# Finer split of the last row tile's products, and one landing semaphore per gathered neighbour row in the top-4 graph kernel

A Trainium2 kernel in raw Bass, reviewed for correctness before it was run.

## The reference

~~~python
import numpy as np
import jax
import jax.numpy as jnp
def _softmax(x, axis=-1):
    return jax.nn.softmax(x, axis=axis)
def _gelu(x):
    return jax.nn.gelu(x, approximate=True)
def _silu(x):
    return jax.nn.silu(x)
def _sigmoid(x):
    return jax.nn.sigmoid(x)
def _layernorm(x, axis=-1, eps=1e-05):
    m = jnp.mean(x, axis=axis, keepdims=True)
    v = jnp.var(x, axis=axis, keepdims=True)
    return (x - m) / jnp.sqrt(v + eps)
def _scatter_add(tgt, idx, src, axis=0):
    return tgt.at[idx].add(src)
def _segment_sum(src, seg, n):
    return jax.ops.segment_sum(src, seg, n)
kernel_name = 'mk_adj_resnorm_d1_adj_r2_c4870f'
def setup_inputs(seed: int=0):
    np.random.seed(seed)
    _w = jnp.asarray
    def _rec_inputs():
        import jax
        import jax.numpy as jnp
        _gk = jax.random.key(seed)
        x = -0.001547 + 1.001 * jax.random.normal(jax.random.fold_in(_gk, 1), (1354, 64), jnp.float32)
        _w = (1.0 + jnp.arange(1354, dtype=jnp.float32)) ** (-0.5)
        _w = _w / _w.mean()
        _pij = jnp.clip(0.0118168 * _w[:, None] * _w[None, :], 0.0, 1.0)
        _a = jax.random.uniform(jax.random.fold_in(_gk, 2), (1354, 1354)) < _pij
        _a = jnp.logical_or(_a, jnp.eye(1354, dtype=bool))
        _af = _a.astype(jnp.float32)
        _af = _af * jax.random.uniform(jax.random.fold_in(_gk, 3), (1354, 1354), jnp.float32, 0.05, 1)
        adj = _af
        return (x, adj)
    x, adj = _rec_inputs()
    def _L0_gnn_setup():
        import jax, jax.numpy as jnp
        import numpy as np
        def _laplacian(A):
            d = jnp.sum(A, axis=-1)
            dinv = 1.0 / jnp.sqrt(d)
            return A * dinv[:, None] * dinv[None, :]
        def _poly(A, theta):
            t = jax.nn.sigmoid(theta)
            N = A.shape[-1]
            P = jnp.eye(N, dtype=A.dtype)
            seg = P
            for i in range(theta.shape[0]):
                seg = seg @ A
                P = P + seg * t[i]
            return P
        key = jax.random.key(seed)
        k1, k2, k3, k4 = jax.random.split(key, 4)
        N, DIN, DOUT, K_CHEB = (2048, 64, 64, 2)
        return {'x': jax.random.normal(k1, (N, DIN), dtype=jnp.float32), 'A': jax.random.uniform(k2, (N, N), dtype=jnp.float32), 'theta': jax.random.normal(k3, (K_CHEB,), dtype=jnp.float32), 'W': jax.random.normal(k4, (DOUT, DIN), dtype=jnp.float32) / np.float32(np.sqrt(DIN)), 'b': jnp.zeros((DOUT,), dtype=jnp.float32), 'k': 4}
    _L0_gnn_all = _L0_gnn_setup()
    _L0_gnn_in = {k: v for k, v in _L0_gnn_all.items() if k in ('theta', 'W', 'b')}
    del _L0_gnn_all
    return {'x': x, 'adj': adj, 'L0_gnn_theta': _L0_gnn_in['theta'], 'L0_gnn_W': _L0_gnn_in['W'], 'L0_gnn_b': _L0_gnn_in['b']}
def reference(x, adj, L0_gnn_theta, L0_gnn_W, L0_gnn_b):
    import jax
    import jax.numpy as jnp
    def _L0_gnn_ref(x, A, theta, W, b, k):
        import jax, jax.numpy as jnp
        import numpy as np
        def _laplacian(A):
            d = jnp.sum(A, axis=-1)
            dinv = 1.0 / jnp.sqrt(d)
            return A * dinv[:, None] * dinv[None, :]
        def _poly(A, theta):
            t = jax.nn.sigmoid(theta)
            N = A.shape[-1]
            P = jnp.eye(N, dtype=A.dtype)
            seg = P
            for i in range(theta.shape[0]):
                seg = seg @ A
                P = P + seg * t[i]
            return P
        S = _laplacian(A)
        S = _poly(S, theta)
        S = _laplacian(S)
        rank = jnp.argsort(jnp.argsort(-S, axis=-1), axis=-1)
        mask = jnp.where(rank < k, jnp.float32(1.0), jnp.float32(0.0))
        S = S * mask
        x = S @ x
        return x @ W.T + b
    x = _layernorm(x + _L0_gnn_ref(x, adj, L0_gnn_theta, L0_gnn_W, L0_gnn_b, 4), axis=-1)
    return x
_drawn_inputs = setup_inputs
def setup_inputs(seed=0):
    import zlib
    import numpy as np
    out = dict(_drawn_inputs(seed))
    spreads = {'L0_gnn_b': (0.0, 0.1)}
    factors = {'L0_gnn_theta': 64.0}
    for name, (base, spread) in spreads.items():
        noise = np.random.default_rng([zlib.crc32(name.encode()), seed]).standard_normal(out[name].shape)
        drawn = base * np.exp(spread * noise) if base else spread * noise
        out[name] = jnp.asarray(drawn.astype(out[name].dtype))
    for name, factor in factors.items():
        out[name] = (out[name] * factor).astype(out[name].dtype)
    return out
~~~

## The kernel before

This version passed the check below.

~~~python
import concourse.bass as bass
from concourse import mybir
from concourse.alu_op_type import AluOpType as ALU
from contextlib import ExitStack
def build_poly_top4_gnn(nc, x, x_t, adj, theta, w_t, b, out):
    fp32, fp16, bf16, u32 = mybir.dt.float32, mybir.dt.float16, mybir.dt.bfloat16, mybir.dt.uint32
    ACT = mybir.ActivationFunctionType
    N, C = x.shape
    P = 128
    T = -(-N // P)
    LAST = N - (T - 1) * P
    K1 = P - LAST
    K2 = 2 * LAST - K1
    BH, BL = T - 1, T + 1
    NL = BL * P
    PITCH = (T - 1) * P + 16 * -(-LAST // 16)
    BANK = 512
    CHUNKS = [(c, min(c + BANK, N)) for c in range(0, N, BANK)]
    S = 2.0 ** 15
    TOPK = 4
    NT = 2
    FILLS = [(0, 0, 8, 0), (0, 8, 16, 0), (1, 0, 8, 2), (1, 8, 16, 2), (0, 16, BH + BL, 3), (1, 16, BH + BL, 4)]
    LAST_CHUNKS = [(0, 2 * BANK, N), (0, 0, BANK), (0, BANK, 2 * BANK - P), (1, 2 * BANK - P, 2 * BANK)]
    HI_BY_VECTOR = [0, 2, 5, 8]
    SLOTS = 3
    EPS = 1e-5
    WARM_UP = 12
    rows = lambda t: P if t < T - 1 else LAST
    ctx = ExitStack()
    with ctx:
        sb = lambda name, shape, dt: ctx.enter_context(nc.sbuf_tensor(name, shape, dt))
        sem = lambda name: ctx.enter_context(nc.semaphore(name))
        A = sb("A", [P, T, N], fp32)
        RH = sb("RH", [P, T, N], fp16)
        RL = sb("RL", [P, T, NL], fp16)
        RT = sb("RT", [P, BH + BL, PITCH], fp16)
        prod = sb("prod", [P, SLOTS, N], fp32)
        row_a = sb("row_a", [P, N], fp32)
        row_b = sb("row_b", [P, N], fp32)
        ident = sb("ident", [P, P], fp16)
        dS = sb("dS", [P, T], fp32)
        rdS = sb("rdS", [P, T], fp32)
        c0 = sb("c0", [P, T], fp32)
        Dp = sb("Dp", [P, 32], fp32)
        Up = sb("Up", [P, 32], fp32)
        Fp = sb("Fp", [P, 32], fp32)
        col_t = sb("col_t", [P, 32], fp32)
        uraw = sb("uraw", [P, T], fp32)
        wraw = sb("wraw", [P, T], fp32)
        rD = sb("rD", [P, T], fp32)
        d2 = sb("d2", [P, T], fp32)
        E = sb("E", [P, T], fp32)
        G = sb("G", [P, T], fp32)
        th = sb("th", [P, 2], fp32)
        t01 = sb("t01", [P, 2], fp32)
        t0s = sb("t0s", [P, 1], fp32)
        t1s = sb("t1s", [P, 1], fp32)
        eps = sb("eps", [P, 1], fp32)
        b_row = sb("b_row", [P, C], fp32)
        top = sb("top", [P, 8], fp32)
        tops = sb("tops", [P, 4, 8], fp32)
        idx = sb("idx", [P, 2, 8], u32)
        wgt = sb("wgt", [P, 2, TOPK], fp32)
        stats = sb("stats", [P, 6], fp32)
        mv = sb("mv", [P, 2, 2], fp32)
        std = sb("std", [P, 2], fp32)
        rstd = sb("rstd", [P, 1], fp32)
        xt_sb = prod[0:C, 0, :]
        y_sb = prod[:, 1, 0:T * C]
        wt_sb = prod[0:C, 2, 0:C]
        z = row_b[:, 0:2 * TOPK * C].rearrange("p (s k c) -> p s k c", s=2, k=TOPK)
        xres = row_b[:, 512:512 + T * C].rearrange("p (t c) -> p t c", t=T)
        o = row_b[:, 512 + T * C:512 + T * C + 2 * C].rearrange("p (s c) -> p s c", s=2)
        acc = ctx.enter_context(nc.psum_tensor("acc", [P, 2, 3 * BANK], fp32))
        tp = ctx.enter_context(nc.psum_tensor("tp", [P, 2, 8 * P], fp16))
        y_acc = tp[:, :, :].rearrange("p s c -> p (s c)").bitcast(fp32)
        y_dram = nc.dram_tensor("y_scratch", (N, C), fp32, kind="Internal").ap()
        col_dram = [nc.dram_tensor(f"col_scratch{n}", (T * P,), fp32, kind="Internal").ap() for n in range(3)]
        adj_landed = [sem(f"adj_landed{t}") for t in range(T)]
        small_landed = sem("small_landed")
        theta_landed = sem("theta_landed")
        b_landed = sem("b_landed")
        xres_landed = sem("xres_landed")
        cleared = sem("cleared")
        ident0 = sem("ident0")
        ident_ready = sem("ident_ready")
        cols_set = sem("cols_set")
        sums_ready = sem("sums_ready")
        rd_ready = sem("rd_ready")
        hi_ready = sem("hi_ready")
        lo_ready = sem("lo_ready")
        t_ready = sem("t_ready")
        t0_ready = sem("t0_ready")
        y_ready = sem("y_ready")
        y_copied = sem("y_copied")
        y_stored = sem("y_stored")
        tp_ready = sem("tp_ready")
        tp_copied = sem("tp_copied")
        rt_landed = [sem(f"rt_landed{t}") for t in range(NT, T)]
        rt_ready = sem("rt_ready")
        mixed_ready = sem("mixed_ready")
        dup_landed = sem("dup_landed")
        hi_own = sem("hi_own")
        uraw_done = sem("uraw_done")
        spare_sqrt = sem("spare_sqrt")
        acc_ready = sem("acc_ready")
        last_chunk = sem("last_chunk")
        prod_ready = sem("prod_ready")
        slot_free = sem("slot_free")
        D_ready = sem("D_ready")
        E_ready = sem("E_ready")
        rd2_ready = sem("rd2_ready")
        colt_ready = sem("colt_ready")
        col_stored = [sem(f"col_stored{n}") for n in range(3)]
        row_landed = [sem(f"row_landed{n}") for n in range(3)]
        row_free = sem("row_free")
        picks_ready = sem("picks_ready")
        z_landed = [sem(f"z_landed{n}") for n in range(2)]
        z_used = sem("z_used")
        mv_ready = sem("mv_ready")
        std_ready = sem("std_ready")
        o_ready = sem("o_ready")
        o_stored = [sem(f"o_stored{n}") for n in range(2)]
        dve_done = sem("dve_done")
        block = ctx.enter_context(nc.Block())
        def hi_of(t):
            if t in HI_BY_VECTOR:
                return hi_own, HI_BY_VECTOR.index(t) + 1
            return hi_ready, len([u for u in range(t + 1) if u not in HI_BY_VECTOR])
        @block.sync
        def _(sp):
            for t in range(T):
                sp.dma_start(A[0:rows(t), t, :], adj[t * P:t * P + rows(t), :]).then_inc(adj_landed[t], 16)
                if t == 3:
                    sp.dma_start(xt_sb, x_t[:, :]).then_inc(small_landed, 16)
                    sp.dma_start(wt_sb, w_t[:, :]).then_inc(small_landed, 16)
            sp.dma_start(th[:, :], theta.partition_broadcast(P)).then_inc(theta_landed, 16)
            sp.dma_start(b_row[:, :], b.partition_broadcast(P)).then_inc(b_landed, 16)
            def transpose_by_dma(i):
                n = P if i < T - 1 else PITCH - (T - 1) * P
                sp.wait_ge(lo_ready, i + 1)
                sp.wait_ge(mixed_ready, i + 1)
                if i == T - 1:
                    sp.wait_ge(dup_landed, 32)
                sp.dma_start_transpose(RT[:, 0:BH, i * P:i * P + n],
                                       RH[0:n, i, 0:BH * P]).then_inc(rt_landed[i - NT], 16)
                sp.dma_start_transpose(RT[:, BH:BH + BL, i * P:i * P + n], RL[0:n, i, :]).then_inc(rt_landed[i - NT], 16)
            def to_every_partition(n, row):
                sp.wait_ge(colt_ready, n + 1)
                for q in range(4):
                    dst = col_dram[n].rearrange("(t q c) -> q t c", q=4, c=32)[q]
                    sp.dma_start(dst, col_t[32 * q:32 * q + T, :]).then_inc(col_stored[n], 16)
                sp.wait_ge(col_stored[n], 64)
                if n == 2:
                    sp.wait_ge(row_free, T)
                sp.dma_start(row[:, :], col_dram[n][0:N].partition_broadcast(P)).then_inc(row_landed[n], 16)
            def transposed(tiles):
                for i in tiles:
                    sp.wait_ge(rt_landed[i - NT], 32)
                    sp.sem_inc(rt_ready, 1)
            for i in range(NT, 6):
                transpose_by_dma(i)
            transposed(range(NT, 5))
            to_every_partition(0, row_a)
            sp.wait_ge(lo_ready, T)
            sp.wait_ge(mixed_ready, T)
            sp.dma_start(RH[LAST:P, T - 1, :], RH[0:K1, T - 1, :]).then_inc(dup_landed, 16)
            sp.dma_start(RL[LAST:K2, T - 1, 0:N], RH[K1:LAST, T - 1, :]).then_inc(dup_landed, 16)
            for i in range(6, 7):
                transpose_by_dma(i)
            transposed(range(5, 7))
            to_every_partition(1, row_b)
            for i in range(7, T):
                transpose_by_dma(i)
            transposed(range(7, T))
            to_every_partition(2, row_a)
            sp.dma_start(xres[:, 0:T - 1, :], x[0:(T - 1) * P, :].rearrange("(t p) c -> p t c", p=P)).then_inc(xres_landed, 16)
            sp.dma_start(xres[0:LAST, T - 1, :], x[(T - 1) * P:N, :]).then_inc(xres_landed, 16)
            for i in range(T):
                sp.wait_ge(o_ready, i + 1)
                sp.dma_start(out[i * P:i * P + rows(i), :], o[0:rows(i), i % 2, :]).then_inc(o_stored[i % 2], 16)
            sp.wait_ge(o_stored[0], 16 * (T - T // 2))
            sp.wait_ge(o_stored[1], 16 * (T // 2))
        @block.gpsimd
        def _(pool):
            nc.gpsimd.memset(ident[:, :], 0.0).then_inc(ident0, 1)
            pool.wait_ge(ident0, 1)
            nc.gpsimd.affine_select(out=ident[:, :], in_=ident[:, :], compare_op=ALU.not_equal, fill=1.0,
                                    base=0, pattern=[[-1, P]], channel_multiplier=1).then_inc(ident_ready, 1)
            nc.gpsimd.memset(RL[:, :, N:NL], 0.0).then_inc(cleared, 1)
            pool.wait_ge(cleared, 1)
            for t in range(T):
                m, c = rows(t), N - LAST
                pool.wait_ge(*hi_of(t))
                nc.gpsimd.tensor_copy(RL[0:m, t, N:N + K1], RH[0:m, t, c:c + K1])
                nc.gpsimd.tensor_copy(RL[0:m, t, N + K1:N + P], RH[0:m, t, c:N])
                nc.gpsimd.tensor_copy(RL[0:m, t, N + P:N + K2 + K1], RH[0:m, t, c + K1:N]).then_inc(mixed_ready, 1)
            pool.wait_ge(y_stored, 32)
            for i in range(T):
                m = rows(i)
                pool.wait_ge(picks_ready, i + 1)
                if i >= 2:
                    pool.wait_ge(z_used, i - 1)
                for k in range(TOPK):
                    pool.indirect_dma_start(z[0:m, i % 2, k, :], None, y_dram[:, :],
                                            bass.IndirectOffsetOnAxis(ap=idx[0:m, i % 2, k:k + 1], axis=0)
                                            ).then_inc(z_landed[i % 2], 16)
        @block.scalar
        def _(act):
            def row_sum(t):
                m = rows(t)
                act.wait_ge(adj_landed[t], 16)
                nc.scalar.activation(RH[0:m, t, :], A[0:m, t, :], ACT.Copy, scale=1.0 / S,
                                     accum_out=dS[0:m, t:t + 1]).then_inc(sums_ready, 1)
            def hi_part(t):
                if t in HI_BY_VECTOR:
                    return
                m = rows(t)
                act.wait_ge(rd_ready, t + 1)
                nc.scalar.activation(RH[0:m, t, :], A[0:m, t, :], ACT.Copy,
                                     scale=rdS[0:m, t:t + 1]).then_inc(hi_ready, 1)
            act.wait_ge(cols_set, 1)
            nc.scalar.activation(std[:, 0:1], rdS[:, 0:1], ACT.Copy)
            row_sum(0)
            row_sum(1)
            hi_part(1)
            for t in range(2, T):
                row_sum(t)
                if t > 2:
                    hi_part(t - 1)
            act.wait_ge(cols_set, 2)
            act.wait_ge(rd_ready, T)
            nc.scalar.activation(Dp[:, 0:T], rdS[:, :], ACT.Sqrt, scale=1.0 / S).then_inc(D_ready, 1)
            hi_part(T - 1)
            act.wait_ge(theta_landed, 16)
            nc.scalar.activation(t01[:, :], th[:, :], ACT.Sigmoid).then_inc(t_ready, 1)
            nc.scalar.activation(std[:, 0:1], eps[:, :], ACT.Sqrt).then_inc(spare_sqrt, 1)
            act.wait_ge(y_ready, 1)
            nc.scalar.activation(y_sb[:, 0:(T - 1) * C], y_acc[:, 0:(T - 1) * C], ACT.Copy).then_inc(y_copied, 1)
            nc.scalar.activation(y_sb[0:LAST, (T - 1) * C:T * C], y_acc[0:LAST, (T - 1) * C:T * C],
                                 ACT.Copy).then_inc(y_copied, 1)
            act.wait_ge(y_copied, 2)
            act.dma_start(y_dram[0:(T - 1) * P, :].rearrange("(t p) c -> p t c", p=P),
                          y_sb[:, 0:(T - 1) * C].rearrange("p (t c) -> p t c", c=C)).then_inc(y_stored, 16)
            act.dma_start(y_dram[(T - 1) * P:N, :],
                          y_sb[0:LAST, (T - 1) * C:T * C]).then_inc(y_stored, 16)
            def take_product(i):
                g, s, m = i % 2, i % SLOTS, rows(i)
                act.wait_ge(acc_ready, i + 1)
                if i < SLOTS:
                    act.wait_ge(y_stored, 32)
                else:
                    act.wait_ge(slot_free, i - SLOTS + 1)
                nc.scalar.activation(prod[0:m, s, :], acc[0:m, g, 0:N], ACT.Copy,
                                     scale=t1s[0:m, :]).then_inc(prod_ready, 1)
            def take_std(i):
                m = rows(i)
                act.wait_ge(mv_ready, i + 1)
                nc.scalar.activation(std[0:m, i % 2:i % 2 + 1], mv[0:m, i % 2, 1:2], ACT.Sqrt,
                                     bias=eps[0:m, :]).then_inc(std_ready, 1)
            act.wait_ge(t0_ready, 1)
            for i in range(SLOTS):
                take_product(i)
            act.wait_ge(rd2_ready, 1)
            nc.scalar.activation(E[:, :], d2[:, :], ACT.Sqrt).then_inc(E_ready, 1)
            act.wait_ge(spare_sqrt, 1)
            take_product(3)
            take_std(0)
            take_product(4)
            take_std(1)
            for i in range(5, T - 1):
                take_std(i - 3)
                take_product(i)
            take_std(T - 4)
            act.wait_ge(slot_free, T - SLOTS)
            for c, (g, a, z_) in enumerate(LAST_CHUNKS):
                act.wait_ge(last_chunk, c + 1)
                nc.scalar.activation(prod[0:LAST, (T - 1) % SLOTS, a:z_], acc[0:LAST, g, a:z_],
                                     ACT.Copy, scale=t1s[0:LAST, :]).then_inc(prod_ready, 1)
                if c < 2:
                    take_std(T - 3 + c)
            take_std(T - 1)
        @block.vector
        def _(dve):
            count = [0]
            def then(ins):
                count[0] += 1
                ins.then_inc(dve_done, 1)
                dve.wait_ge(dve_done, count[0])
            nc.vector.memset(dS[:, :], 1.0)
            nc.vector.memset(uraw[:, :], 1.0)
            nc.vector.memset(wraw[:, :], 1.0)
            nc.vector.memset(rdS[:, :], 1.0).then_inc(cols_set, 1)
            nc.vector.memset(eps[:, :], EPS)
            nc.vector.memset(Up[:, :], 0.0)
            nc.vector.memset(Fp[:, :], 0.0)
            nc.vector.memset(Dp[:, :], 0.0).then_inc(cols_set, 1)
            dve.wait_ge(cols_set, 2)
            def reciprocal_sum(t):
                m = rows(t)
                dve.wait_ge(sums_ready, t + 1)
                nc.vector.reciprocal(rdS[0:m, t:t + 1], dS[0:m, t:t + 1]).then_inc(rd_ready, 1)
            def lo_part(t):
                m = rows(t)
                if t in HI_BY_VECTOR:
                    dve.wait_ge(rd_ready, t + 1)
                    nc.vector.tensor_scalar(RH[0:m, t, :], A[0:m, t, :], rdS[0:m, t:t + 1], None,
                                            ALU.mult).then_inc(hi_own, 1)
                if 0 < t < T - 1:
                    reciprocal_sum(t + 1)
                dve.wait_ge(*hi_of(t))
                nc.vector.scalar_tensor_tensor(out=RL[0:m, t, 0:N], in0=A[0:m, t, :], scalar=rdS[0:m, t:t + 1],
                                               in1=RH[0:m, t, :], op0=ALU.mult, op1=ALU.subtract
                                               ).then_inc(lo_ready, 1)
                if t == 0:
                    reciprocal_sum(1)
            reciprocal_sum(0)
            for t in range(T):
                lo_part(t)
                for f, (i, b0, b1, after) in enumerate(FILLS):
                    if t == after:
                        dve.wait_ge(tp_ready, f + 1)
                        nc.vector.tensor_copy(RT[:, b0:b1, i * P:(i + 1) * P],
                                              tp[:, f % 2, 0:(b1 - b0) * P].rearrange("p (b c) -> p b c", c=P)
                                              ).then_inc(tp_copied, 1)
                if t == T - 2:
                    dve.wait_ge(D_ready, 1)
                    nc.vector.transpose(col_t[:, :], Dp[:, :]).then_inc(colt_ready, 1)
            dve.wait_ge(t_ready, 1)
            nc.vector.tensor_scalar(t1s[:, :], t01[:, 1:2], 1.0 / (S * S), None, ALU.mult).then_inc(t0_ready, 1)
            then(nc.vector.tensor_scalar(t0s[:, :], t01[:, 0:1], 1.0 / S, None, ALU.mult))
            nc.vector.tensor_scalar(c0[:, :], rdS[:, :], t0s[:, :], None, ALU.mult)
            nc.vector.reciprocal(rD[:, :], Dp[:, 0:T])
            def times_row(sums, row, spare, done):
                halves = spare[:, :].bitcast(bf16).rearrange("p (h c) -> p h c", h=2)
                for t in range(T):
                    m = rows(t)
                    if t >= 2:
                        dve.wait_ge(done, t - 1)
                    nc.vector.scalar_tensor_tensor(out=halves[0:m, t % 2, :], in0=A[0:m, t, :], scalar=1.0,
                                                   in1=row[0:m, :], op0=ALU.mult, op1=ALU.mult,
                                                   accum_out=sums[0:m, t:t + 1]).then_inc(done, 1)
                dve.wait_ge(done, T)
            dve.wait_ge(row_landed[0], 16)
            times_row(uraw, row_a, row_b, uraw_done)
            then(nc.vector.scalar_tensor_tensor(out=Up[:, 0:T], in0=uraw[:, :], scalar=1.0 / S, in1=rdS[:, :],
                                                op0=ALU.mult, op1=ALU.mult))
            dve.wait_ge(col_stored[0], 64)
            nc.vector.transpose(col_t[:, :], Up[:, :]).then_inc(colt_ready, 1)
            dve.wait_ge(row_landed[1], 16)
            times_row(wraw, row_b, row_a, row_free)
            then(nc.vector.scalar_tensor_tensor(out=wraw[:, :], in0=wraw[:, :], scalar=1.0 / S, in1=rdS[:, :],
                                                op0=ALU.mult, op1=ALU.mult))
            then(nc.vector.tensor_scalar(wraw[:, :], wraw[:, :], t01[:, 1:2], None, ALU.mult))
            then(nc.vector.scalar_tensor_tensor(out=d2[:, :], in0=Up[:, 0:T], scalar=t01[:, 0:1], in1=wraw[:, :],
                                                op0=ALU.mult, op1=ALU.add))
            then(nc.vector.tensor_tensor(d2[:, :], d2[:, :], rD[:, :], ALU.mult))
            then(nc.vector.tensor_scalar(d2[:, :], d2[:, :], 1.0, None, ALU.add))
            nc.vector.reciprocal(d2[:, :], d2[:, :]).then_inc(rd2_ready, 1)
            dve.wait_ge(E_ready, 1)
            then(nc.vector.tensor_tensor(Fp[:, 0:T], E[:, :], Dp[:, 0:T], ALU.mult))
            dve.wait_ge(col_stored[1], 64)
            nc.vector.transpose(col_t[:, :], Fp[:, :]).then_inc(colt_ready, 1)
            nc.vector.tensor_tensor(G[:, :], E[:, :], rD[:, :], ALU.mult)
            def add_first_order(i, a, z_):
                m, s = rows(i), i % SLOTS
                then(nc.vector.scalar_tensor_tensor(out=prod[0:m, s, a:z_], in0=A[0:m, i, a:z_],
                                                    scalar=c0[0:m, i:i + 1], in1=prod[0:m, s, a:z_],
                                                    op0=ALU.mult, op1=ALU.add))
                if a <= i * P < z_:
                    then(nc.vector.tensor_tensor(prod[0:m, s, i * P:i * P + m], prod[0:m, s, i * P:i * P + m],
                                                 ident[0:m, 0:m], ALU.add))
            def scale_columns(i, a, z_):
                m, s = rows(i), i % SLOTS
                then(nc.vector.tensor_tensor(prod[0:m, s, a:z_], prod[0:m, s, a:z_], row_a[0:m, a:z_], ALU.mult))
            def pick(i):
                m, s = rows(i), i % SLOTS
                if i >= 2:
                    dve.wait_ge(z_landed[i % 2], 64 * (i // 2))
                nc.vector.max_index(idx[0:m, i % 2, :], top[0:m, :], prod[0:m, s, :]).then_inc(slot_free, 1)
                nc.vector.tensor_scalar(wgt[0:m, i % 2, :], top[0:m, 0:TOPK], G[0:m, i:i + 1], None,
                                        ALU.mult).then_inc(picks_ready, 1)
            def combine(i):
                m, s = rows(i), i % 2
                dve.wait_ge(z_landed[s], 64 * (i // 2 + 1))
                dve.wait_ge(picks_ready, i + 1)
                if i >= 2:
                    dve.wait_ge(o_stored[s], 16 * (i // 2))
                src = xres[0:m, i, :]
                for k in range(TOPK):
                    ins = nc.vector.scalar_tensor_tensor(out=o[0:m, s, :], in0=z[0:m, s, k, :],
                                                         scalar=wgt[0:m, s, k:k + 1], in1=src,
                                                         op0=ALU.mult, op1=ALU.add)
                    if k == TOPK - 1:
                        ins.then_inc(z_used, 1)
                        dve.wait_ge(z_used, i + 1)
                    else:
                        then(ins)
                    src = o[0:m, s, :]
                then(nc.vector.bn_stats(stats[0:m, :], o[0:m, s, :]))
                nc.vector.bn_aggr(mv[0:m, s, :], stats[0:m, :]).then_inc(mv_ready, 1)
            def normalise(i):
                m, s = rows(i), i % 2
                dve.wait_ge(std_ready, i + 1)
                then(nc.vector.reciprocal(rstd[0:m, :], std[0:m, s:s + 1]))
                nc.vector.tensor_scalar(o[0:m, s, :], o[0:m, s, :], mv[0:m, s, 0:1], rstd[0:m, :],
                                        ALU.subtract, ALU.mult).then_inc(o_ready, 1)
            for i in range(T - 1):
                dve.wait_ge(prod_ready, i + 1)
                add_first_order(i, 0, N)
                if i == 0:
                    dve.wait_ge(row_landed[2], 16)
                scale_columns(i, 0, N)
                then(nc.vector.max(top[0:P, :], prod[:, i % SLOTS, :]))
                pick(i)
                if i == 0:
                    dve.wait_ge(xres_landed, 32)
                    dve.wait_ge(b_landed, 16)
                    nc.vector.tensor_tensor(xres[:, 0:T - 1, :], xres[:, 0:T - 1, :],
                                            b_row[:, :].unsqueeze(1).to_broadcast([P, T - 1, C]), ALU.add)
                    then(nc.vector.tensor_tensor(xres[0:LAST, T - 1, :], xres[0:LAST, T - 1, :],
                                                 b_row[0:LAST, :], ALU.add))
                if i >= 2:
                    normalise(i - 2)
                if i >= 1:
                    combine(i - 1)
            for c, (_, a, z_) in enumerate(LAST_CHUNKS):
                dve.wait_ge(prod_ready, T + c)
                add_first_order(T - 1, a, z_)
                scale_columns(T - 1, a, z_)
                then(nc.vector.max(tops[0:LAST, c, :], prod[0:LAST, (T - 1) % SLOTS, a:z_]))
                if c == 0:
                    normalise(T - 3)
                if c == 1:
                    combine(T - 2)
                    normalise(T - 2)
            then(nc.vector.max(top[0:LAST, :], tops[0:LAST, :, :]))
            pick(T - 1)
            combine(T - 1)
            normalise(T - 1)
        @block.tensor
        def _(pe):
            pe.wait_ge(ident_ready, 1)
            with pe.Fori(0, WARM_UP):
                for _ in range(4):
                    nc.tensor.matmul(acc[:, 1, 0:P], ident[:, :], ident[:, :], start=True, stop=True)
            def transpose_blocks(f):
                t, b0, b1, _ = FILLS[f]
                if f >= 2:
                    pe.wait_ge(tp_copied, f - 1)
                for j in range(b0, b1):
                    src = RH[:, t, j * P:(j + 1) * P] if j < BH else RL[:, t, (j - BH) * P:(j - BH + 1) * P]
                    last = nc.tensor.transpose(tp[:, f % 2, (j - b0) * P:(j - b0 + 1) * P], src, ident[:, :])
                last.then_inc(tp_ready, 1)
            def products(place, i, m, k, chunks=CHUNKS):
                if k < T - 1:
                    terms = [(P, k, RH), (P, k, RL), (P, BH + k, RH)]
                else:
                    terms = [(P, BH + BL - 2, RH), (K2, BH + BL - 1, RL)]
                for n, (rows_k, block_k, moving) in enumerate(terms):
                    for a, z_ in chunks:
                        last = nc.tensor.matmul(acc[0:m, place, a:z_], RT[0:rows_k, block_k, bass.ds(i * P, m)],
                                                moving[0:rows_k, k, a:z_],
                                                start=k == 0 and n == 0, stop=k == T - 1 and n == len(terms) - 1)
                return last
            pe.wait_ge(*hi_of(0))
            transpose_blocks(0)
            pe.wait_ge(lo_ready, 1)
            transpose_blocks(1)
            pe.wait_ge(tp_copied, 2)
            products(0, 0, P, 0)
            pe.wait_ge(lo_ready, 2)
            transpose_blocks(2)
            transpose_blocks(3)
            products(0, 0, P, 1)
            pe.wait_ge(lo_ready, 3)
            products(0, 0, P, 2)
            pe.wait_ge(tp_copied, 4)
            for k in range(3):
                products(1, 1, P, k)
            pe.wait_ge(mixed_ready, 2)
            transpose_blocks(4)
            transpose_blocks(5)
            for k in range(3, T):
                pe.wait_ge(lo_ready, k + 1)
                if k == 6:
                    pe.wait_ge(tp_copied, len(FILLS))
                    pe.wait_ge(small_landed, 32)
                    for t in range(T):
                        m = rows(t)
                        last = nc.tensor.matmul(y_acc[0:m, t * C:(t + 1) * C], xt_sb[:, t * P:t * P + m], wt_sb,
                                                start=True, stop=True)
                    last.then_inc(y_ready, 1)
                if k == T - 1:
                    pe.wait_ge(dup_landed, 32)
                last0 = products(0, 0, P, k)
                last1 = products(1, 1, P, k)
            last0.then_inc(acc_ready, 1)
            last1.then_inc(acc_ready, 1)
            with pe.Fori(2, T - 2, 2) as i:
                for h in range(2):
                    pe.wait_ge(prod_ready, i + (h - 1))
                    pe.wait_ge(rt_ready, i + (h - 1))
                    for k in range(T):
                        last = products(h, i + h, P, k)
                    last.then_inc(acc_ready, 1)
            pe.wait_ge(rt_ready, T - NT)
            for c, (g, a, z_) in enumerate(LAST_CHUNKS):
                pe.wait_ge(prod_ready, T - 2 + g)
                for k in range(T):
                    last = products(g, T - 1, LAST, k, [(a, z_)])
                last.then_inc(last_chunk, 1)
    return nc
def kernel(x, adj, L0_gnn_theta, L0_gnn_W, L0_gnn_b):
    import numpy as np
    import concourse.bacc as bacc
    from concourse.bass_utils import run_bass_kernel_spmd
    nc = bacc.Bacc("TRN2", target_bir_lowering=False, num_devices=1)
    x, adj, w = np.asarray(x), np.asarray(adj), np.asarray(L0_gnn_W)
    arrays = {
        "x_dram": np.ascontiguousarray(x),
        "xt_dram": np.ascontiguousarray(x.T),
        "adj_dram": np.ascontiguousarray(adj),
        "theta_dram": np.ascontiguousarray(L0_gnn_theta),
        "wt_dram": np.ascontiguousarray(w.T),
        "b_dram": np.ascontiguousarray(L0_gnn_b),
    }
    args = [nc.dram_tensor(n, a.shape, mybir.dt.from_np(a.dtype), kind="ExternalInput").ap() for n, a in arrays.items()]
    out = nc.dram_tensor("out_dram", x.shape, mybir.dt.from_np(x.dtype), kind="ExternalOutput").ap()
    build_poly_top4_gnn(nc, *args, out)
    return run_bass_kernel_spmd(nc, [arrays], core_ids=[0]).results[0]["out_dram"]
~~~

## The change

The tail of the kernel is shortened by cutting the last row tile's product into five column chunks instead of four, so that evacuation, scaling and the running maxima follow the matmuls in smaller steps. Each of the four gathers per row tile gets its own landing semaphore, so the weighted sum can start on the first neighbour row while the others are in flight. The guard on reusing the index and weight buffers becomes `z_used`, which the weighted sum of two tiles earlier already raises.

~~~diff
--- before.py
+++ after.py
@@ -19,9 +19,10 @@
     S = 2.0 ** 15
     TOPK = 4
     NT = 2
     FILLS = [(0, 0, 8, 0), (0, 8, 16, 0), (1, 0, 8, 2), (1, 8, 16, 2), (0, 16, BH + BL, 3), (1, 16, BH + BL, 4)]
-    LAST_CHUNKS = [(0, 2 * BANK, N), (0, 0, BANK), (0, BANK, 2 * BANK - P), (1, 2 * BANK - P, 2 * BANK)]
+    LAST_CHUNKS = [(0, 2 * BANK, N), (0, 0, BANK), (0, BANK, BANK + P), (0, BANK + P, 2 * BANK - P),
+                   (1, 2 * BANK - P, 2 * BANK)]
     HI_BY_VECTOR = [0, 2, 5, 8]
     SLOTS = 3
     EPS = 1e-5
     WARM_UP = 12
@@ -57,9 +58,9 @@
         t1s = sb("t1s", [P, 1], fp32)
         eps = sb("eps", [P, 1], fp32)
         b_row = sb("b_row", [P, C], fp32)
         top = sb("top", [P, 8], fp32)
-        tops = sb("tops", [P, 4, 8], fp32)
+        tops = sb("tops", [P, len(LAST_CHUNKS), 8], fp32)
         idx = sb("idx", [P, 2, 8], u32)
         wgt = sb("wgt", [P, 2, TOPK], fp32)
         stats = sb("stats", [P, 6], fp32)
         mv = sb("mv", [P, 2, 2], fp32)
@@ -114,9 +115,9 @@
         col_stored = [sem(f"col_stored{n}") for n in range(3)]
         row_landed = [sem(f"row_landed{n}") for n in range(3)]
         row_free = sem("row_free")
         picks_ready = sem("picks_ready")
-        z_landed = [sem(f"z_landed{n}") for n in range(2)]
+        z_landed = [[sem(f"z_landed{n}_{k}") for k in range(TOPK)] for n in range(2)]
         z_used = sem("z_used")
         mv_ready = sem("mv_ready")
         std_ready = sem("std_ready")
         o_ready = sem("o_ready")
@@ -203,9 +204,9 @@
                     pool.wait_ge(z_used, i - 1)
                 for k in range(TOPK):
                     pool.indirect_dma_start(z[0:m, i % 2, k, :], None, y_dram[:, :],
                                             bass.IndirectOffsetOnAxis(ap=idx[0:m, i % 2, k:k + 1], axis=0)
-                                            ).then_inc(z_landed[i % 2], 16)
+                                            ).then_inc(z_landed[i % 2][k], 16)
         @block.scalar
         def _(act):
             def row_sum(t):
                 m = rows(t)
@@ -375,20 +376,20 @@
                 then(nc.vector.tensor_tensor(prod[0:m, s, a:z_], prod[0:m, s, a:z_], row_a[0:m, a:z_], ALU.mult))
             def pick(i):
                 m, s = rows(i), i % SLOTS
                 if i >= 2:
-                    dve.wait_ge(z_landed[i % 2], 64 * (i // 2))
+                    dve.wait_ge(z_used, i - 1)
                 nc.vector.max_index(idx[0:m, i % 2, :], top[0:m, :], prod[0:m, s, :]).then_inc(slot_free, 1)
                 nc.vector.tensor_scalar(wgt[0:m, i % 2, :], top[0:m, 0:TOPK], G[0:m, i:i + 1], None,
                                         ALU.mult).then_inc(picks_ready, 1)
             def combine(i):
                 m, s = rows(i), i % 2
-                dve.wait_ge(z_landed[s], 64 * (i // 2 + 1))
                 dve.wait_ge(picks_ready, i + 1)
                 if i >= 2:
                     dve.wait_ge(o_stored[s], 16 * (i // 2))
                 src = xres[0:m, i, :]
                 for k in range(TOPK):
+                    dve.wait_ge(z_landed[s][k], 16 * (i // 2 + 1))
                     ins = nc.vector.scalar_tensor_tensor(out=o[0:m, s, :], in0=z[0:m, s, k, :],
                                                          scalar=wgt[0:m, s, k:k + 1], in1=src,
                                                          op0=ALU.mult, op1=ALU.add)
                     if k == TOPK - 1:
~~~

## The check

The check is the build for the chip, then a run in the instruction-level simulator with its race detector on. The run must end, and the outputs must be finite and agree with the reference within bounds. The ways it can end:

A. it passes
B. a data race: two accesses to the same memory (SBUF, PSUM or DRAM) that nothing orders, a PSUM bank conflict among them
C. a semaphore race: a wait that different increments can meet, or an increment or clear that is not ordered with a wait and can change what the wait sees
D. deadlock or hang: instructions wait on each other for ever, whether the build finds the cycle, the simulator stops, or the run times out
E. NaN or inf turns up in an output or on the way
F. wrong values: finite, but they differ from the reference by more than the check allows
G. a read of memory that was never written or still holds another tile's data, or an access out of bounds
H. the build refuses the kernel: no space, an operand or instruction that the hardware rules do not allow, or a check of the builder such as low-precision accumulation
I. the chip stops the program with an error

## The review, before the run

The sizes are N = 1354, P = 128, T = 11, LAST = 74, BANK = 512, TOPK = 4 and SLOTS = 3.

**Gather semaphores (safe).**
- `z_landed[s][k]` receives 16 per tile of parity s. The pool issues tile i only after `pool.wait_ge(z_used, i - 1)`, so combine(i-2) is done.
- combine(i-2) has waited for all four semaphores of that parity. At most one DMA is therefore in flight per semaphore, and `16 * (i // 2 + 1)` is exact. For i = 10 the wait is 96, after six DMAs.

**Reuse of `idx` and `wgt` (safe).**
- pick(i) now waits `z_used >= i - 1`, and combine(i-2) always precedes pick(i) in the Vector program. For i = 10, combine(9) has already run, so the wait cannot hang.
- combine(i-2) observed every gather that read `idx[:, s]`, and its final multiply-add is covered by `z_used`. Both write-after-read hazards are closed.

**Counts in the tail (safe).**
- `last_chunk` rises to 5, and ACT waits for 1 to 5.
- `prod_ready` reaches 10 + 5 = 15, and Vector waits for `T + c`, that is 11 to 15.
- `take_std` still runs at c = 0, c = 1 and after the loop. `normalise(T - 3)`, `combine(T - 2)` and `normalise(T - 2)` keep their places, so no cycle appears.
- Slot 10 % 3 = 1 is guarded by `act.wait_ge(slot_free, T - SLOTS)`.

**Shapes (safe).**
- `tops` is `[P, 5, 8]` and all five rows are written before the final max over 40 values.
- The chunks 1024–1354, 0–512, 512–640, 640–896 and 896–1024 cover every column once.
- The diagonal at 1280 falls only in chunk 0.
- The count is roughly 76 semaphores against the 256 on the core, of which some are reserved.

**PSUM banks in the tail (least trust).** `acc` is `[P, 2, 3 * BANK]` in fp32, so place 0 owns banks 0–2 and place 1 owns banks 3–5 of that tensor. Before the change the four chunks used banks 2, 0, 1 and 4, all different. The new chunks land as follows:

- c = 0: place 0, columns 1024–1354, bank 2
- c = 1: place 0, columns 0–512, bank 0
- c = 2: place 0, columns 512–640, bank 1
- c = 3: place 0, columns 640–896, bank 1
- c = 4: place 1, columns 896–1024, bank 4

Chunks 2 and 3 share bank 1 on the same partitions, 0–73. After chunk 2 the PE raises `last_chunk` to 3, and ACT then reads `acc[0:LAST, 0, 512:640]`.

The PE's only guard before chunk 3 is `pe.wait_ge(prod_ready, T - 2 + g)`, which is `prod_ready >= 9` with g = 0. Row tile 8 met that long ago. Nothing makes chunk 3's matmuls wait for ACT's evacuation of chunk 2, which is the 13th `prod_ready`.

The overlap is also likely in time. ACT first sits in `take_std(T - 2)`, which waits for Vector's combine(9), so its read of chunk 2 probably starts with chunk 3 under way. Chunk 3 is about 32 matmuls of 256 columns.

The columns are disjoint, but the PSUM page of the Trainium skill says that two engines on one bank and quadrant collide whatever columns they touch. It asks for semaphore guards by bank and quadrant. The `start=True` of chunk 3 also clears the written-bits of the whole bank while ACT may be reading it.

**Numerics.** Clearing bits does not clear data and chunk 2's sum is complete, so an ordered read would be right. `y_acc` already relies on several `start=True` groups in one bank that are read only at the end. Wrong values are therefore not the first symptom expected. The remaining doubt is whether the detector compares banks or only bytes.

A guard of `prod_ready >= T + 2` (13) before chunk 3's first matmul would order the pair. So would keeping consecutive chunks in different banks.

Chances: A 0.16, B 0.75, C 0.03, D 0.01, E 0.005, F 0.015, G 0.015, H 0.01, I 0.005.

Forecast: B

## The result

The version failed with a data race.

~~~text
PsumBankConflict: PSUM bank conflict (core 0): Activation READ(acc) and the earlier PE WRITE(acc) both use PSUM bank 1, partitions 0-31, and nothing orders them: the earlier instruction is PE instruction #1191 and engine Activation is only synchronized with PE instructions through #1159. Two engines may not access one 2048-byte PSUM bank within the same 32-partition quadrant at the same time, reads included and whether or not their bytes overlap (here partitions 0-73 on PE and 0-73 on Activation): the bank is one single-ported RAM per partition and the hardware does not arbitrate. On trn2 the NEFF runs to completion and NRT reports TRAINIUM_NC_ERROR_TYPE_PSUM_COLLISION (NRT_EXEC_COMPLETED_WITH_ERR, code 1004), a colliding read can return corrupted data and a colliding Activation or DVE write is mostly dropped; measured for every pairing of a PE write, an Activation read or write and a DVE read or write in one block, clean across quadrants and across banks. Order the two with a semaphore wait, or put them on different banks. (neuron-cc's scheduler fences such pairs, in a pass concourse does not run; Tile serializes the accesses to each PSUM bank.)
Prior Instruction I-1928 :  PE Matmult out=[dt.float32@acc_set+640:[[3072, 74], [1, 256]]] in=[dt.float16@RL_set+16000:[[16896, 94], [1, 256]], dt.float16@RT_set+29840:[[29920, 94], [1, 74]]] start_tensor_calc=False stop_tensor_calc=True tile_size=(128, 128) tile_position=(0, 0)  update:S[last_chunk]++1
Current Instruction I-492 : ACT Activation wait:S[last_chunk]>=3 out=[dt.float32@prod_set+1866:[[4062, 74], [1, 128]]] in=[dt.float32@acc_set+512:[[3072, 74], [1, 128]], 0, dt.float32@t1s_set:[[1, 74], [1, 1]], 0] func=ActivationFunctionType.Copy  update:S[prod_ready]++1
~~~

## The repair

A later version passed the same check. Against the failing version:

~~~diff
--- before.py
+++ after.py
@@ -20,7 +20,7 @@
     TOPK = 4
     NT = 2
     FILLS = [(0, 0, 8, 0), (0, 8, 16, 0), (1, 0, 8, 2), (1, 8, 16, 2), (0, 16, BH + BL, 3), (1, 16, BH + BL, 4)]
-    LAST_CHUNKS = [(0, 2 * BANK, N), (0, 0, BANK), (0, BANK, BANK + P), (0, BANK + P, 2 * BANK - P),
+    LAST_CHUNKS = [(0, 2 * BANK, N), (0, 0, BANK), (1, BANK, BANK + P), (0, BANK + P, 2 * BANK - P),
                    (1, 2 * BANK - P, 2 * BANK)]
     HI_BY_VECTOR = [0, 2, 5, 8]
     SLOTS = 3
@@ -507,7 +507,7 @@
                     last.then_inc(acc_ready, 1)
             pe.wait_ge(rt_ready, T - NT)
             for c, (g, a, z_) in enumerate(LAST_CHUNKS):
-                pe.wait_ge(prod_ready, T - 2 + g)
+                pe.wait_ge(prod_ready, T - 2 + g if c < len(LAST_CHUNKS) - 1 else T + 2)
                 for k in range(T):
                     last = products(g, T - 1, LAST, k, [(a, z_)])
                 last.then_inc(last_chunk, 1)
~~~

## Which parts matter

Each of these was run through the same check:

- only the part of the repair at lines 23 to 23 (from `LAST_CHUNKS = [(0, 2 * BANK, N), (0, 0, BANK), (0, BANK, BANK + P), (0`) of the failing version: failed with a data race, as before
- only the part of the repair at lines 510 to 510 (from `pe.wait_ge(prod_ready, T - 2 + g)`) of the failing version: failed with a data race, as before

## Why

The fault is two entries of the new `LAST_CHUNKS` that share one PSUM bank: `(0, BANK, BANK + P), (0, BANK + P, 2 * BANK - P)`. The tensor `acc` is `[P, 2, 3 * BANK]` in fp32 and a bank holds 512 fp32 values. Chunk 2 (columns 512–640) and chunk 3 (columns 640–896) both lie in bank 1 of place 0, on partitions 0–73. Before the change the four chunks used four different banks.

The order of events follows from the PE's tail loop. A chunk takes 10 × 3 + 2 = 32 matmuls, and its last one raises `last_chunk`. After chunk 2 the count is 3, which releases ACT's read of `acc[0:LAST, g, a:z_]` at columns 512–640.

The PE does not stop there. Its guard for chunk 3 is `pe.wait_ge(prod_ready, T - 2 + g)`, which is 9 with g = 0. That covers row tile 8, the previous user of place 0, and says nothing about the evacuation of chunk 2, which is the 13th `prod_ready`. So the PE writes chunk 3 into bank 1 with no order against ACT's read.

The message agrees with this count. ACT waits `S[last_chunk]>=3` and reads `acc_set+512`, 128 wide. The PE matmul writes `acc_set+640`, 256 wide, and raises `last_chunk`. ACT is synchronized through PE instruction #1159 and the conflicting one is #1191. The gap of 32 is one chunk, so these are the last matmuls of chunks 2 and 3.

The columns are disjoint. The tool counts the whole bank within a 32-partition quadrant, so that does not help.

The repair has two parts, and both are needed:

- Line 23 moves chunk 2 to place 1, `(1, BANK, BANK + P)`. Bank 1 now belongs to chunk 3 alone, which removes the reported pair. Chunk 2 lands in bank 4 instead, where chunk 4 (place 1, columns 896–1024) also lies.
- Line 510 makes the last chunk wait for `T + 2`, that is 13: ten full products plus chunks 0, 1 and 2. ACT raises the 13th on its read of chunk 2, so chunk 4 cannot touch bank 4 before that read has finished.

With line 23 alone, chunk 4 waits for only 10 and the same kind of race moves to bank 4, between chunks 2 and 4. With line 510 alone, chunks 2 and 3 still share bank 1. Each part alone failed with a data race. The text of those two failures is not printed, so the pair named for each is read from the code.

Together the two parts cure the fault. One separates the banks, and the other adds a real wait on the reader where a bank is still shared.

The split of `z_landed`, the `z_used` guard in `pick` and the larger `tops` are untouched by the repair and stand in the passing version. They have nothing to do with the failure.

The smaller alternative, leaving the chunks in place and holding chunk 3 for `prod_ready >= T + 2`, was not run. The evidence also does not settle how far the two accesses overlapped in time, nor what the added wait costs.

## On a chip

Yes, if the accesses overlap in time: the PSUM page of the Trainium skill says the hardware does not arbitrate between two engines on one bank and quadrant, so the run can be expected to end with status 1004, and ACT's read of chunk 2 may return wrong values, near the edge of the overlap even without that status. The code does nothing to keep them apart. No run on a chip is shown, so how often they would meet is open.

## The review in hindsight

The forecast was right. The deciding step was to list the bank of each chunk and find that "Chunks 2 and 3 share bank 1 on the same partitions, 0–73", then to put numbers on the guard: `prod_ready >= 9`, where 13 would be needed. Its count of about 32 matmuls per chunk is exactly the gap between the two instruction numbers in the message. The doubt it left open, whether the detector compares banks or only bytes, is settled by the message: it counts the bank.

One remark about a remedy was too loose: "So would keeping consecutive chunks in different banks." The run with line 23 alone has banks 2, 0, 4, 1, 4 in turn. No two neighbours share a bank, yet it failed; by the code, chunk 4 has no wait on ACT's read of chunk 2 two places earlier. The review's own table, with chunk 2 moved to bank 4, would have shown this: each reuse of a bank on the same quadrants needs a wait on its last reader, not just reuse by the next chunk.

## What to carry to other kernels

When work is cut into finer pieces, write down the PSUM bank and the 32-partition quadrants of every piece, not just its columns. For each bank used twice, find the wait that puts the second write after the first reader, and check that its number counts that reader's increment. A guard that was right for one piece per bank may not cover a second piece. After moving a piece to another bank, check the earlier and the later users of that bank too: line 23 alone still failed, and there the code lets chunk 4 reuse bank 4 unguarded.
